# A change to a kernel

A Trainium2 kernel in raw Bass. Each change is traced through the code before it is run; then its result is given, and at the end why.

## The inputs

From the reference program:

~~~python
kernel_name = 'mk_seq_preln_d1_jaxref_r8_a8cc95'
~~~

The reference program's inputs, by name, type and shape:

~~~text
L0_attn_x: float32 [1, 2048, 256]
L0_attn_w_qkv: float32 [384, 256]
L0_attn_w_proj: float32 [256, 256]
L0_attn_q_gain: float32 [16]
L0_ffn_w_router: float32 [256, 8]
L0_ffn_w1: float32 [8, 256, 176]
L0_ffn_w2: float32 [8, 176, 256]
L0_ffn_w3: float32 [8, 256, 176]
L0_ffn_ws1: float32 [256, 352]
L0_ffn_ws2: float32 [352, 256]
L0_ffn_ws3: float32 [256, 352]
~~~

## The kernel

This version passes the check below. Parts that the changes do not touch are left out, as marked.

~~~python
from contextlib import ExitStack
import numpy as np
import concourse.bass as bass
from concourse import mybir
ALU = mybir.AluOpType
ACT = mybir.ActivationFunctionType
AX = mybir.AxisListType.X
F32 = mybir.dt.float32
F32R = mybir.dt.float32r
BF16 = mybir.dt.bfloat16
I32 = mybir.dt.int32
P = 128
T = 2048
D = 256
KD = D // P
NT = T // P
CH = 512
TPC = CH // P
NC = T // CH
NH, NKV, HD = 16, 4, 16
HPG = NH // NKV
# ... lines 22 to 28 stand in the diff
E, F, FS = 8, 176, 352
FH = F // 2
UP = 2 * F
SH = -(-FS // P)
FLAT = NC * SH
TILES = (2 * T - E) // P + E
NYO = 4
SPARE = TILES - 2 * T // P
ROWS = E * T + SPARE * P
PADS = 15
ID, WEIGHT = D, D + 1
ROW = D + 2
# ... lines 41 to 43 left out
SMALL_STEPS = 11
EXP_LOW, EXP_HIGH = -80.0, 70.0
NPB = 4
NSB = 3
LAG = 2
# ... lines 49 to 71 stand in the diff
    1: [("out", 1, 3)], 4: [("out", 0, 0)], 5: [("step", 0, 0)], 6: [("step", 1, 0)], 8: [("step", 2, 0)],
    9: [("step", 3, 0)], 12: [("out", 0, 1)], 14: [("step", 4, 0)], 15: [("step", 5, 0)], 16: [("step", 0, 1)],
# ... lines 74 to 80 left out
    (2, 0): [("step", 2, 3), ("step", 3, 3)], (4, 0): [("step", 4, 3), ("step", 5, 3)],
    (5, 0): [("step", 7, 2), ("step", 6, 3)], (6, 1): [("step", 7, 3)],
# ... lines 83 to 91 stand in the diff
FLAT_FIRST = (NC - 1) * SH
LOW_ON_DVE = range(4, FLAT)
def shared_rows(m):
    return P if m < SH - 1 else FS - (SH - 1) * P
def first_col(u):
    j, kt = UNITS[u]
    return max(0, kt - TPC * j) * P
def on_diagonal(u):
    j, kt = UNITS[u]
    return kt >= TPC * j
def build(nc, x, w_qkv, w_proj, q_gain, w_router, w1, w2, w3, ws1, ws2_in, ws3, rope_cos, rope_sin, out):
    x_t = x.rearrange("a (t p) d -> (a p) t d", p=P)
    out_t = out.rearrange("a (t p) d -> (a p) t d", p=P)
    with ExitStack() as ctx:
        def sb(name, shape, dt, where=ctx):
            return where.enter_context(nc.sbuf_tensor(name, shape, dt))
        def sem(name):
            return ctx.enter_context(nc.semaphore(name))
        ident = sb("ident", [P, P], F32)
# ... lines 111 to 124 left out
        sel_b = sb("sel_b", [P, TPC + 1, E], BF16)
# ... lines 126 to 136 left out
        sm = sb("sm", [P, 5, NT * HS], F32)
        x_aff = sb("x_aff", [P, 2, NT], F32)
        y_sb = sb("y_sb", [P, NT, D], F32)
        v_sb = sb("v_sb", [P, NT, VW], F32)
# ... lines 141 to 144 left out
        qk = sb("qk", [P, 2, PAIRS + 1, T], F32R, attn)
# ... lines 146 to 175 left out
        sb("hold_parity", [P, (PAIRS + 1) * T], F32)
        prep = ExitStack()
        qkv = sb("qkv", [P, NT, QKV], F32, prep)
# ... lines 179 to 187 stand in the diff
        parts = sb("parts", [P, NSPLIT, 2, PIECE_COLS], F32R, split)
        split.close()
        part1 = sb("part1", [P, QKV * D // P], BF16, prep)
        part2 = sb("part2", [P, QKV * D // P + QKV * D // P // GROUP], BF16, prep)
        xT_hi = sb("xT_hi", [P, 2, KD, CH], F32R, prep)
        xT_lo = sb("xT_lo", [P, 2, KD, CH], F32R, prep)
        tern = sb("tern", [P, 2, 3, D], BF16, prep)
        wload = sb("wload", [P, 2, 3, D], F32, prep)
        wb_proj = sb("wb_proj", [P, 2 * D], BF16, prep)
        cos_sb = sb("cos_sb", [P, NT, HD], F32, prep)
        sin_sb = sb("sin_sb", [P, NT, HD], F32, prep)
# ... lines 199 to 205 stand in the diff
        prep.close()
        x2T = sb("x2T", [P, NC, 2, KD, CH], F32R)
# ... lines 208 to 212 left out
        ws2 = sb("ws2", [P, 2, SH, D], F32R)
# ... lines 214 to 217 left out
        ps = ctx.enter_context(nc.psum_tensor("ps", [P, 8, CH], F32))
        O_BANK, X_BANK = 6, 7
# ... lines 220 to 223 left out
        ld_raw = [sem(f"ld_raw{i}") for i in range(NRAW)]
# ... lines 225 to 227 left out
        ld_ws = sem("ld_ws")
# ... lines 229 to 232 left out
        consts = sem("consts")
        small_done = sem("small_done")
# ... lines 235 to 240 left out
        ternT = sem("ternT")
        wT_ready = sem("wT_ready")
        aff_ready = sem("aff_ready")
        xn_ready = sem("xn_ready")
        xT_psum = sem("xT_psum")
        xT_hi_ready = sem("xT_hi_ready")
# ... lines 247 to 253 stand in the diff
        s_ready = sem("s_ready")
        exp_done = sem("exp_done")
# ... lines 256 to 266 left out
        zeroed = sem("zeroed")
        copied_pool = sem("copied_pool")
        copied_act = sem("copied_act")
        padded = sem("padded")
# ... lines 271 to 298 left out
        rows_d = nc.dram_tensor("rows_by_expert", (ROWS, ROW), F32, kind="Internal").ap()
        w13_d = nc.dram_tensor("w13_parts", (P, 2, KD, E, UP), F32, kind="Internal").ap()
        ws_d = nc.dram_tensor("ws_parts", (P, 2, KD, 2, FS), F32, kind="Internal").ap()
# ... lines 302 to 307 stand in the diff
            after_attention = use - X_LAST - len(ORDER) + uses(AFTER)
            return O_BANK if after_attention > 1 and after_attention % 2 == 0 else X_BANK
        def line(ap):
            return ap.rearrange("p t h d -> p (t h d)")
# ... lines 312 to 316 left out
        def pieces_of(n):
            kind, *at = PIECES[n]
            if kind == "shared":
                k, = at
                rows = slice(k * P, (k + 1) * P)
# ... lines 322 to 326 left out
            if kind == "up":
                w, k, half = at
# ... lines 329 to 349 left out
        def _(sp):
# ... lines 351 to 354 left out
            sp.dma_start(gain[:], q_gain.partition_broadcast(P)).then_inc(ld_small, 16)
            sp.dma_start(wr_f[:], w_router.rearrange("(k p) e -> p k e", p=P)).then_inc(ld_small, 16)
# ... lines 357 to 371 stand in the diff
                for r, at, shape, src, _ in pieces_of(n):
                    sp.dma_start(shaped(raw[0:r, n % NRAW, at:at + size_of(shape)], shape), src
                                 ).then_inc(ld_raw[n % NRAW], 16)
            def store_parts(n):
                sp.wait_ge(split_done, n + 1)
                for r, at, shape, _, to in pieces_of(n):
# ... lines 378 to 391 stand in the diff
            sp.dma_start(res[:], x_t[:, 0:TPC, :]).then_inc(ld_res, 16)
            sp.wait_ge(x_free, X_LAST)
            sp.dma_start(ws[:].bitcast(F32), ws_d).then_inc(ld_ws, 16)
            sp.dma_start(ws2[:].bitcast(F32)[:, :, 0:SH - 1], ws2_d[:, :, 0:SH - 1]).then_inc(ld_ws, 16)
            last_rows = shared_rows(SH - 1)
            sp.dma_start(ws2[0:last_rows].bitcast(F32)[:, :, SH - 1], ws2_d[0:last_rows, :, SH - 1]).then_inc(ld_ws, 16)
            sp.wait_ge(x_free, step_use(3, 0))
            sp.dma_start(res[:], x_t[:, TPC:2 * TPC, :]).then_inc(ld_res, 16)
            for part in range(2):
                sp.dma_start(w13[:, part].bitcast(F32), w13_d[:, part]).then_inc(ld_w13, 16)
            for j in range(2, NC):
                sp.wait_ge(x_free, step_use(3, j - 1))
                sp.dma_start(res[:], x_t[:, j * TPC:(j + 1) * TPC, :]).then_inc(ld_res, 16)
            sp.wait_ge(pv_done, NPB + NU * NKV)
# ... lines 406 to 409 left out
            for i in range(TILES):
                row = nc.sync.value_load(tile_r[0:1, i:i + 1], min_val=0, max_val=ROWS - P)
# ... lines 412 to 414 left out
                sp.dma_start(xg[:, i % NXG, :], rows_d[bass.ds(row, P), :]).then_inc(ld_xg[i % NXG], 16)
# ... lines 416 to 426 left out
        def _(pool):
            nc.gpsimd.memset(ident[:], 0.0).then_inc(consts, 1)
# ... lines 429 to 440 stand in the diff
                                        pattern=[[-1, P]], channel_multiplier=1).then_inc(consts, 1)
            for t, keep in ((below, ALU.is_gt), (upto, ALU.is_ge)):
                nc.gpsimd.affine_select(out=t[:], in_=t[:], compare_op=keep, fill=0.0, base=0,
# ... lines 444 to 450 stand in the diff
                pool.wait_ge(consts, numbered + 2)
                nc.gpsimd.tensor_copy(to, ints[:, 0:n]).then_inc(consts, 1)
                pool.wait_ge(consts, numbered + 3)
                numbered += 2
            assert numbered == CONSTS - 2
            nc.gpsimd.tensor_copy(reach[:], bases[:]).then_inc(consts, 1)
            pool.wait_ge(ld_small, 64)
            steps = {"n": 0}
            def small(ins):
                steps["n"] += 1
                ins.then_inc(small_done, 1)
                pool.wait_ge(small_done, steps["n"])
            G = nc.gpsimd
            bound, minus, over = small_w[:, 0, :], small_w[:, 1, :], small_w[:, 2, :]
            small(G.tensor_scalar(bound, gain[:], float(HD), 0.0, ALU.mult, ALU.max))
            small(G.tensor_scalar(minus, gain[:], -float(HD), 0.0, ALU.mult, ALU.max))
            small(G.tensor_tensor(bound, bound, minus, ALU.add))
            small(G.tensor_scalar(over, bound, -2.0, (EXP_HIGH - EXP_LOW) / SCALE, ALU.mult, ALU.add))
# ... lines 469 to 479 stand in the diff
                    ins = nc.gpsimd.tensor_scalar(x_sb[:, t, :], x_sb[:, t, :], x_aff[:, 0, t:t + 1],
                                                  x_aff[:, 1, t:t + 1], ALU.mult, ALU.add)
                ins.then_inc(xn_ready, 1)
            def mask(g, u):
                pool.wait_ge(exp_done, NSB + 2 * NU * g + 2 * (u + 1))
                pool.sem_inc(pool_passed, 1)
                c0 = first_col(u)
                t = prob[:, u % NPB, :, c0:c0 + P]
                nc.gpsimd.affine_select(out=t, in_=t, compare_op=ALU.is_ge, fill=0.0, base=0,
                                        pattern=[[0, HPG], [1, P]], channel_multiplier=-1).then_inc(mask_done, 1)
            def split_piece(n):
                pool.wait_ge(ld_raw[n % NRAW], raw_loaded(n))
                if n >= NSPLIT:
                    pool.wait_ge(st_parts[n % NSPLIT], parts_stored(n - NSPLIT))
                for r, at, shape, _, _ in pieces_of(n):
                    a, hi, lo = (t[0:r, at:at + size_of(shape)] for t in (
                        raw[:, n % NRAW], parts[:, n % NSPLIT, 0], parts[:, n % NSPLIT, 1]))
                    nc.gpsimd.tensor_copy(hi, a).then_inc(split_step, 1)
# ... lines 498 to 522 left out
            def send_rows(j, part):
                if part == 0:
                    pool.wait_ge(padded, 16 * (ROWS // (PADS * P)))
# ... lines 526 to 552 left out
            def hidden_low(n):
# ... lines 554 to 557 left out
                nc.gpsimd.tensor_tensor(hid_lo[0:r, n % 2, :], hid[0:r, n % 2, :], hid_hi[0:r, n % 2, :].bitcast(F32),
                                        ALU.subtract).then_inc(hid_lo_pool, 1)
# ... lines 560 to 571 left out
        def _(act):
# ... lines 573 to 578 left out
            def high_part_x(c):
                act.wait_ge(xT_psum, c + 1)
# ... lines 581 to 583 left out
            def take_qkv(c):
                for t in range(TPC * c, TPC * (c + 1)):
                    act.wait_ge(qkv_psum, t + 1)
                    nc.scalar.copy(qkv[:, t, :], ps[:, 4 + t % 3, 0:QKV]).then_inc(qkv_ready, 1)
            def magnitude_and_sign(n, size):
                wb, mag, sign = weight_parts(n, size)
# ... lines 590 to 595 stand in the diff
            act.wait_ge(ternT, 1)
            nc.scalar.copy(wqT[:].rearrange("p k c -> p (k c)"), xb[:, 0:KD * QKV]).then_inc(wT_ready, 1)
            take_qkv(0)
            high_part_x(1)
# ... lines 600 to 605 stand in the diff
                c0 = first_col(u)
                for hf in range(2):
                    n = 2 * u + hf
                    act.wait_ge(s_ready, 2 * NU * g + n + 1)
                    if hf == 0:
                        act.wait_ge(pv_done, NU * g + u + 1)
                    b = 2 * (n % NSB)
                    nc.scalar.activation(prob[:, u % NPB, 2 * hf:2 * hf + 2, c0:CH], ps[:, b:b + 2, c0:CH],
                                         ACT.Exp, scale=SCALE).then_inc(exp_done, 1)
# ... lines 615 to 628 left out
                nc.scalar.activation(sc[:, 1], sc[:, 0], ACT.Exp, scale=-1.0).then_inc(score_ready, 1)
            def steps(events):
# ... lines 631 to 637 stand in the diff
                exps(NKV - 1, u)
                steps(LAST_GROUP.get(u - 2, ()))
# ... lines 640 to 655 left out
            act.wait_ge(pv_done, NPB + NU * NKV)
# ... lines 657 to 698 left out
        def _(dve):
            chain = {"n": 0, "base": 0}
            def link(ins):
                chain["n"] += 1
                ins.then_inc(vseq, 1)
                dve.wait_ge(vseq, chain["base"] + chain["n"])
# ... lines 705 to 721 left out
            def round_weights(n, rows):
                dve.wait_ge(ld_w[n], 16)
                wb, _, _ = weight_parts(n, rows * D)
                V.tensor_copy(wb, wload[:, n, 0:rows, :].rearrange("p r d -> p (r d)")).then_inc(wb_ready, 1)
            def group_scales(n, rows):
                gr, size = rows * D // GROUP, rows * D
# ... lines 728 to 735 left out
                link(V.tensor_single_scalar(low, scale_b, 257.0 / 512.0, ALU.mult))
            def ternary(n, rows):
# ... lines 738 to 744 stand in the diff
                    c = slice(g * GROUP, (g + 1) * GROUP)
                    ins = V.scalar_tensor_tensor(val[:, c], mag[:, c], low[:, g:g + 1], sign[:, c], ALU.is_gt, ALU.mult)
# ... lines 747 to 752 left out
                V.tensor_tensor(wt, wb, diff, ALU.add).then_inc(tern_ready, 1)
# ... lines 754 to 759 left out
            def affine_x(c0, c1):
                t0, t1 = TPC * c0, TPC * c1
# ... lines 762 to 776 left out
            group_scales(0, QKV // P)
            ternary(0, QKV // P)
            low_part_x(0)
# ... lines 780 to 841 stand in the diff
                              ).then_inc(v_ready, 1)
            def copy_output(g, j):
                dve.wait_ge(pv_done, NPB + NU * g + LAST_OF[j] + 1)
                V.tensor_copy(o_sb[:], ps[:, O_BANK, :]).then_inc(o_copied, 1)
            def take_output(g, j):
                next_use()
                o = ps[:, X_BANK, :].rearrange("p (t h d) -> p t h d", t=TPC, h=HPG)
                link(V.reciprocal(rec[:], o[:, :, :, HD]))
                for t in range(TPC):
                    ins = V.tensor_tensor(
                        y_sb[:, TPC * j + t, bass.ds(g * HPG * HD, HPG * HD)].rearrange("p (h d) -> p h d", d=HD),
                        o[:, t, :, 0:HD], rec[:, t, :].unsqueeze(2).broadcast_to([P, HPG, HD]), ALU.mult)
                ins.then_inc(x_free, 1)
            def output(g, j):
                copy_output(g, j)
# ... lines 857 to 903 stand in the diff
                take_output(g - 1, NC - 1)
                output(g, 0)
# ... lines 906 to 917 stand in the diff
            def rows_of(j):
                return y_sb[:, j * TPC:(j + 1) * TPC, :]
            RMS, LN = slice(TPC, 2 * TPC), slice(0, TPC)
            def row_stats(j, where):
                if where is RMS:
                    dve.wait_ge(x_free, X_LAST + ORDER.index(("out", 0, j)) + 1)
# ... lines 924 to 937 left out
            def low_part(n, j):
                bank = next_bank()
                if n < 2:
                    dve.wait_ge(yT_hi_ready, 2 * j + n + 1)
                    hi, lo = yT_hi[:, n, :], yT_lo[:, n, :]
                else:
                    dve.wait_ge(x2T_hi_ready, 2 * j + n - 3)
                    hi, lo = x2T_hi[j][:, n - 4, :], x2T_lo[j][:, n - 4, :]
                V.tensor_tensor(lo, ps[:, bank, :], hi.bitcast(F32), ALU.subtract).then_inc(x_free, 1)
            def add_residual(n, j):
# ... lines 948 to 950 left out
                t0 = 2 * (n - 2)
# ... lines 952 to 954 left out
                if n == 3:
                    link(ins)
                    dve.sem_inc(x_free, 1)
                else:
                    ins.then_inc(x_free, 1)
# ... lines 960 to 967 left out
            def logits(j):
# ... lines 969 to 971 left out
                dve.sem_inc(x_free, 1)
                dve.sem_inc(logit_ready, 1)
            def choose(j):
# ... lines 975 to 986 left out
                V.tensor_single_scalar(sel_b[:, 0:TPC, :], rank, 1.5, ALU.is_lt).then_inc(sel_ready, 1)
# ... lines 988 to 995 left out
            def place(j):
                bank = next_bank()
                got = ps[:, bank, 0:(TPC + 1) * E].rearrange("p (t e) -> p t e", e=E)
                at = sc[:, 3]
# ... lines 1000 to 1006 left out
                dve.sem_inc(x_free, 1)
            def list_tiles():
# ... lines 1009 to 1019 left out
                past = wide[:, 0:TILES * E].rearrange("p (i e) -> p i e", e=E)
# ... lines 1021 to 1037 left out
            def hidden_low(n):
# ... lines 1039 to 1041 left out
                V.tensor_tensor(hid_lo[0:r, n % 2, :], hid[0:r, n % 2, :], hid_hi[0:r, n % 2, :].bitcast(F32),
                                ALU.subtract).then_inc(hid_lo_dve, 1)
# ... lines 1044 to 1134 left out
            def tile_hidden(i):
                dve.wait_ge(sil2_ready, i + 1)
                V.scalar_tensor_tensor(hid2[:, i % 2, :], sil2[:, i % 2, :], xg[:, i % NXG, WEIGHT:WEIGHT + 1],
                                       ps[:, i % 2, F:UP], ALU.mult, ALU.mult).then_inc(hid2_ready, 1)
# ... lines 1139 to 1143 left out
            def tile_out(i):
# ... lines 1145 to 1147 left out
                V.tensor_tensor(yo[:, i % NYO, :], ps[:, 4 + i % 2, 0:D], yl[:, i % 2, :], ALU.add).then_inc(yo_ready, 1)
# ... lines 1149 to 1177 left out
        def _(pe):
            M = nc.tensor.matmul
            pe.sem_inc(exp_done, NSB)
            pe.sem_inc(pv_done, NPB)
            pe.sem_inc(o_copied, 1)
            pe.wait_ge(consts, CONSTS)
            def turn_ternary(n, rows):
                pe.wait_ge(tern_ready, n + 1)
                for k in range(KD):
                    for r in range(rows):
                        o = (k * rows + r) * P
                        ins = nc.tensor.transpose(xb[:, o:o + P], tern[:, n, r, k * P:(k + 1) * P], ident_b[:])
                return ins
            def turn_x(c):
                pe.wait_ge(xn_ready, c + 1)
                if c >= 2:
                    pe.wait_ge(xT_lo_ready, c - 1)
                for k in range(KD):
                    for t in range(TPC):
                        ins = nc.tensor.transpose(ps[:, 2 * (c % 2) + k, t * P:(t + 1) * P],
                                                  x_sb[:, TPC * c + t, k * P:(k + 1) * P], ident[:])
                ins.then_inc(xT_psum, 1)
            def project(c):
                pe.wait_ge(xT_hi_ready, c + 1)
                pe.wait_ge(xT_lo_ready, c + 1)
                if c == 0:
                    pe.wait_ge(wT_ready, 1)
                for t in range(TPC * c, TPC * (c + 1)):
                    if t >= 3:
                        pe.wait_ge(qkv_ready, t - 2)
                    n = 0
                    for part in (xT_hi, xT_lo):
                        for k in range(KD):
                            o = (t % TPC) * P
                            ins = M(ps[:, 4 + t % 3, 0:QKV], part[:, c % 2, k, o:o + P], wqT[:, k, :],
# ... lines 1213 to 1244 stand in the diff
                for hf in range(2):
# ... lines 1246 to 1253 stand in the diff
                    ins.then_inc(s_ready, 1)
            diagonal = [u for u in range(NU) if on_diagonal(u)]
            def times_values(g, u):
                j, kt = UNITS[u]
# ... lines 1258 to 1262 left out
                if on_diagonal(u):
                    pe.wait_ge(mask_done, len(diagonal) * g + diagonal.index(u) + 1)
                else:
                    pe.wait_ge(exp_done, NSB + 2 * NU * g + 2 * (u + 1))
# ... lines 1267 to 1281 left out
            def step(n, j):
# ... lines 1283 to 1286 left out
                pe.wait_ge(x_free, use - (2 if use > X_LAST + len(ORDER) - uses(AFTER) + 1 else 1))
                if n in (0, 1):
                    if n == 0:
                        pe.wait_ge(x_free, X_LAST + ORDER.index(("out", 0, j)) + 1)
                    turn_half(bank, y_sb[:, TPC * j:TPC * (j + 1), :], n)
                elif n in (2, 3):
                    if n == 2:
                        pe.wait_ge(x_free, step_use(1, j))
# ... lines 1295 to 1306 left out
                elif n == 6:
                    pe.wait_ge(x_free, step_use(5, j))
# ... lines 1309 to 1327 left out
            def exchange(g, schedule, q, parts_next):
                for kind, *args in schedule.get(q, ()):
                    if kind == "out":
# ... lines 1331 to 1340 stand in the diff
                        turn_ternary(1, D // P).then_inc(x_full, 1)
                    else:
                        step(*args)
            def attend(g, schedule, following, parts_next=None):
# ... lines 1345 to 1362 stand in the diff
            assert xuse["n"] == X_MID
            for g in range(1, NKV - 1):
                xuse["base"], xuse["n"] = X_MID + (g - 1) * uses(MID_GROUP), 0
                attend(g, MID_GROUP, True, NC + 1 + g)
# ... lines 1367 to 1370 left out
            def up(n):
                j, m = divmod(n, SH)
                r = shared_rows(m)
                if m == 0:
                    pe.wait_ge(x2T_hi_ready, 2 * j + 2)
                    pe.wait_ge(x_free, step_use(5, j))
# ... lines 1377 to 1379 left out
                for w, done, free in ((0, h1_ready, sil_ready), (1, h3_ready, hid_ready)):
# ... lines 1381 to 1388 left out
                    ins.then_inc(done, 1)
# ... lines 1390 to 1414 left out
            pe.wait_ge(exp_done, NSB + 2 * NU * NKV)
# ... lines 1416 to 1491 left out
def kernel(**inputs):
# ... lines 1493 to 1495 left out
    arrays, args = {}, {}
    def give(name, a):
        a = np.ascontiguousarray(a)
        arrays[f"in_{name}"] = a
        args[name] = nc.dram_tensor(f"in_{name}", a.shape, mybir.dt.from_np(a.dtype), kind="ExternalInput").ap()
    for name, key in _INS.items():
        give(name, inputs[key])
    cos, sin = rope_tables()
    give("rope_cos", cos)
    give("rope_sin", sin)
    args["out"] = nc.dram_tensor("out", (1, T, D), F32, kind="ExternalOutput").ap()
# ... lines 1507 to 1510 left out
~~~

## The check

Each version is built for the chip and then run in the instruction-level simulator with its race detector on. The run must end, and the outputs must be finite and agree with the reference within bounds. A version can fail by a data race, a semaphore race, a deadlock, NaN or inf, wrong values, a read of memory that it has not written, or a refusal by the build. The simulator fills memory that was never written with NaN and refuses most reads of bytes that still belong to an earlier tile.

## Change 1, to the kernel above

~~~diff
--- before.py
+++ after.py
@@ -22,7 +22,6 @@
 QKV = (NH + 2 * NKV) * HD
 HS = HPG + 1
 SLOT = 64
-KR = 3 * HD + 2
 PAIRS = HPG // 2
 VW = 32
 GROUP = 128
@@ -49,23 +48,23 @@
 UNITS = [(j, kt) for j in range(NC) for kt in range(TPC * (j + 1))]
 NU = len(UNITS)
 LAST_OF = [max(u for u, (c, _) in enumerate(UNITS) if c == j) for j in range(NC)]
-RPC = 3
-ROUNDS = RPC * NC
+ROUNDS = NC
+QKD = (HS + 1) * HD
+HI, LO = 0, 1
+Q_PARTS, K_PARTS = (HI, LO, HI), (HI, HI, LO)
+MOVES = 2 * len(Q_PARTS) + len(K_PARTS)
+K_BY_ACT = 2
 PIECES = [("shared", k) for k in range(KD)] + [("shared down",)]
 PIECES += [("up", w, k, half) for w in range(2) for k in range(KD) for half in range(2)]
 PIECES += [("down", h, pair) for h in range(2) for pair in range(E // 2)]
 PIECE_COLS = 3 * D
 NRAW, NSPLIT = 3, 2
-CONSTS = 25
+CONSTS = 24
 NXG = 8
-NEXT_ROUNDS = {26 + r: [("round", 1, r)] for r in range(ROUNDS - 2)}
-NEXT_ROUNDS[NU - 1] = [("round", 1, r) for r in (ROUNDS - 2, ROUNDS - 1)]
+NEXT_ROUNDS = {26 + 2 * r: [("round", 1, r)] for r in range(ROUNDS)}
 FIRST_GROUP = {
-    0: [("round", 0, 3)], 1: [("round", 0, 4), ("round", 0, 5)], 4: [("out", 0, 0)],
-    8: [("round", 0, 6), ("round", 0, 7)], 9: [("round", 0, 8)], 12: [("out", 0, 1)],
-    15: [("round", 0, 9)], 16: [("round", 0, 10)], 17: [("round", 0, 11)], 24: [("out", 0, 2)],
-    **{31 + r: [("round", 1, r)] for r in range(ROUNDS - 4)},
-    NU - 1: [("weights",)] + [("round", 1, r) for r in range(ROUNDS - 4, ROUNDS)],
+    0: [("round", 0, 1)], 4: [("out", 0, 0)], 8: [("round", 0, 2)], 12: [("out", 0, 1)], 16: [("round", 0, 3)],
+    24: [("out", 0, 2)], **{30 + 2 * r: [("round", 1, r)] for r in range(ROUNDS)}, NU - 1: [("weights",)],
 }
 MID_GROUP = {1: [("out", 1, 3)], 4: [("out", 0, 0)], 12: [("out", 0, 1)], 24: [("out", 0, 2)], **NEXT_ROUNDS}
 LAST_GROUP = {
@@ -83,9 +82,17 @@
 }
 def uses(schedule):
     return sum(len(v) for v in schedule.values())
-X_FIRST = RPC
+X_FIRST = 1
 X_MID = X_FIRST + uses(FIRST_GROUP)
 X_LAST = X_MID + (NKV - 2) * uses(MID_GROUP)
+def round_use(g, c):
+    if g == 0 and c == 0:
+        return 1
+    schedule, base = (FIRST_GROUP, X_FIRST) if g < 2 else (MID_GROUP, X_MID + (g - 2) * uses(MID_GROUP))
+    before = [v for u in sorted(schedule) for v in schedule[u]]
+    return base + before.index(("round", min(g, 1), c)) + 1
+def moved(g, c):
+    return 16 * (MOVES + (2 if c == 0 else 0)) * (g + 1) - (16 * len(K_PARTS) if c < K_BY_ACT else 0)
 ORDER = [v for u in sorted(LAST_GROUP) for v in LAST_GROUP[u]] + [v for u in sorted(AFTER) for v in AFTER[u]]
 EXP_AT = {19: 0, 31: 1}
 SPLIT_AT = {3: 1, 11: 3, 23: 6}
@@ -179,9 +186,9 @@
         over = ExitStack()
         x_sb = sb("x_sb", [P, NT, D], F32, over)
         over.close()
-        stack = sb("stack", [P, NT, 2 * (PAIRS + 1), SLOT], F32, prep)
+        qT = sb("qT", [P, 2, T], F32R, prep)
         wk_a = sb("wk_a", [P, NT, HS, HD], F32, prep)
-        wk_b = sb("wk_b", [P, NT, HS, HD], F32, prep)
+        wk_b = sb("wk_b", [P, NT, HS + 1, HD], F32, prep)
         wk_c = sb("wk_c", [P, NT, HS, HD], F32, prep)
         split = ExitStack()
         raw = sb("raw", [P, NRAW, PIECE_COLS], F32, split)
@@ -199,7 +206,8 @@
         gain = sb("gain", [P, NH], F32, prep)
         shift = sb("shift", [P, NH], F32, prep)
         small_w = sb("small_w", [P, 3, NH], F32, prep)
-        shift_parts = sb("shift_parts", [P, NH, 2], F32, prep)
+        shift_rows = sb("shift_rows", [P, NH, HD], F32, prep)
+        shT = sb("shT", [P, 2, P], F32R, prep)
         wqT = sb("wqT", [P, KD, QKV], F32R, prep)
         pads = sb("pads", [P, 1, ROW], F32, prep)
         pad_ids = sb("pad_ids", [P, ROWS // P, 1], I32, prep)
@@ -247,7 +255,13 @@
         xT_lo_ready = sem("xT_lo_ready")
         qkv_psum = sem("qkv_psum")
         qkv_ready = sem("qkv_ready")
-        stack_ready = sem("stack_ready")
+        rot_ready = sem("rot_ready")
+        shift_psum = sem("shift_psum")
+        shift_ready = sem("shift_ready")
+        ones_ready = sem("ones_ready")
+        hi_taken = sem("hi_taken")
+        ld_qk = [sem(f"ld_qk{c}") for c in range(NC)]
+        ld_first_k = [sem(f"ld_first_k{c}") for c in range(K_BY_ACT)]
         x_full = sem("x_full")
         x_free = sem("x_free")
         v_ready = sem("v_ready")
@@ -302,6 +316,18 @@
         ws2_d = nc.dram_tensor("ws2_parts", (P, 2, SH, D), F32, kind="Internal").ap()
         w2_d = nc.dram_tensor("w2_parts_d", (FH, 2, E, 2, D), F32, kind="Internal").ap()
         pair_d = nc.dram_tensor("pair_out", (2 * T + ROWS, D), F32, kind="Internal").ap()
+        qk_f, qT_f, shT_f = (t[:].bitcast(F32) for t in (qk, qT, shT))
+        def move_q(queue, g, c, hf, want, done):
+            cs = slice(c * CH, (c + 1) * CH)
+            for n, part in enumerate(Q_PARTS):
+                if part == want:
+                    queue.dma_start(qk_f[n:P:4, (g + 1) % 2, hf, cs],
+                                    qT_f[2 * HD * hf:2 * HD * (hf + 1), part, cs]).then_inc(done, 16)
+        def move_k(queue, g, c, want, done):
+            cs = slice(c * CH, (c + 1) * CH)
+            for n, part in enumerate(K_PARTS):
+                if part == want:
+                    queue.dma_start(qk_f[n:P:4, (g + 1) % 2, PAIRS, cs], qT_f[HPG * HD:QKD, part, cs]).then_inc(done, 16)
         def step_use(n, j):
             return X_LAST + ORDER.index(("step", n, j)) + 1
         def bank_of(use):
@@ -357,15 +383,27 @@
             sp.dma_start(cos_sb[:], rope_cos.rearrange("(t p) d -> p t d", p=P)).then_inc(ld_small, 16)
             sp.dma_start(sin_sb[:], rope_sin.rearrange("(t p) d -> p t d", p=P)).then_inc(ld_small, 16)
             sp.dma_start(wload[:, 1, 0:2, :], w_proj.rearrange("(r p) d -> p r d", p=P)).then_inc(ld_w[1], 16)
-            sp.wait_ge(consts, CONSTS)
-            for b in range(ROWS // (PADS * P)):
-                sp.dma_start(rows_d[b * PADS * P:(b + 1) * PADS * P, :].rearrange("(k p) c -> p k c", p=P),
-                             pads[:].broadcast_to([P, PADS, ROW])).then_inc(zeroed, 16)
-            sp.wait_ge(zeroed, 16 * (ROWS // (PADS * P)))
-            for b in range(ROWS // (PADS * P)):
-                sp.dma_start(rows_d[b * PADS * P:(b + 1) * PADS * P, ID:ID + 1].rearrange("(k p) c -> p k c", p=P),
-                             pad_ids[:, b * PADS:(b + 1) * PADS, :].bitcast(F32),
-                             allow_slow_non_contiguous=True).then_inc(padded, 16)
+            def move_shifts(g):
+                for hf in range(2):
+                    half, row = divmod((2 * g + hf) * 2 * HD, P)
+                    sp.dma_start(qk_f[3:P:4, (g + 1) % 2, hf, :].rearrange("p (a c) -> p a c", c=P),
+                                 shT_f[row:row + 2 * HD, half, :].unsqueeze(1).broadcast_to([2 * HD, T // P, P])
+                                 ).then_inc(ld_qk[0], 16)
+            def move(g, c):
+                if g == 0 and c == 0:
+                    move_shifts(g)
+                for want, ready, at in ((HI, hi_taken, NC * g + c + 1), (LO, x_free, round_use(g, c))):
+                    sp.wait_ge(ready, at)
+                    for hf in range(2):
+                        move_q(sp, g, c, hf, want, ld_qk[c])
+                    if g > 0 or c >= K_BY_ACT:
+                        move_k(sp, g, c, want, ld_qk[c])
+                if g > 0 and c == 0:
+                    move_shifts(g)
+            def clear_rows(b0, b1):
+                for b in range(b0, b1):
+                    sp.dma_start(rows_d[b * PADS * P:(b + 1) * PADS * P, :].rearrange("(k p) c -> p k c", p=P),
+                                 pads[:].broadcast_to([P, PADS, ROW])).then_inc(zeroed, 16)
             def load_raw(n):
                 if n >= NRAW:
                     sp.wait_ge(split_done, n - NRAW + 1)
@@ -378,14 +416,46 @@
                     for part in range(2):
                         sp.dma_start(to[part], shaped(parts_f[0:r, n % NSPLIT, part, at:at + size_of(shape)], shape)
                                      ).then_inc(st_parts[n % NSPLIT], 16)
+            def next_piece(n):
+                if n + NRAW - 1 < len(PIECES):
+                    load_raw(n + NRAW - 1)
+                store_parts(n)
+            def number_pads(b):
+                sp.dma_start(rows_d[b * PADS * P:(b + 1) * PADS * P, ID:ID + 1].rearrange("(k p) c -> p k c", p=P),
+                             pad_ids[:, b * PADS:(b + 1) * PADS, :].bitcast(F32),
+                             allow_slow_non_contiguous=True).then_inc(padded, 16)
             parts_f = parts[:].bitcast(F32)
+            blocks = ROWS // (PADS * P)
+            assert len(PIECES) == 10 + blocks
+            sp.wait_ge(ones_ready, 2)
+            sp.wait_ge(shift_ready, 1)
+            for c in range(NC):
+                move(0, c)
+            sp.wait_ge(consts, CONSTS)
+            clear_rows(0, 4)
+            for c in range(NC):
+                move(1, c)
+            clear_rows(4, 7)
             sp.wait_ge(s_ready, 2 * NU + 2 * (LAG + 1))
             for n in range(NRAW - 1):
                 load_raw(n)
-            for n in range(len(PIECES)):
-                if n + NRAW - 1 < len(PIECES):
-                    load_raw(n + NRAW - 1)
-                store_parts(n)
+            clear_rows(7, blocks)
+            for n in range(4):
+                next_piece(n)
+            for c in range(NC):
+                move(2, c)
+                if c < NC - 1:
+                    next_piece(4 + 2 * c)
+                    next_piece(5 + 2 * c)
+            sp.wait_ge(zeroed, 16 * blocks)
+            for n in range(10, 14):
+                next_piece(n)
+                number_pads(n - 10)
+            for c in range(NC):
+                move(3, c)
+                for n in range(14 + 2 * c, min(16 + 2 * c, len(PIECES))):
+                    next_piece(n)
+                    number_pads(n - 10)
             for b in range(NSPLIT):
                 sp.wait_ge(st_parts[b], parts_stored(len(range(b, len(PIECES), NSPLIT)) * NSPLIT - NSPLIT + b))
             sp.wait_ge(s_ready, 2 * NU * (NKV - 1))
@@ -429,12 +499,9 @@
             nc.gpsimd.memset(ident_b[:], 0.0).then_inc(consts, 1)
             for t in (below, upto, before_b, ones_b):
                 nc.gpsimd.memset(t[:], 1.0).then_inc(consts, 1)
-            for t in (v_sb, sel_b, pads):
+            for t in (v_sb, sel_b, pads, shift_rows):
                 nc.gpsimd.memset(t[:], 0.0).then_inc(consts, 1)
-            past = NT * D // (2 * (PAIRS + 1) * SLOT)
-            nc.gpsimd.memset(stack[:, past, HPG:, KR:SLOT], 0.0).then_inc(consts, 1)
-            nc.gpsimd.memset(stack[:, past + 1:, :, KR:SLOT], 0.0).then_inc(consts, 1)
-            pool.wait_ge(consts, 11)
+            pool.wait_ge(consts, 10)
             nc.gpsimd.memset(v_sb[:, :, HD:HD + 1], 1.0).then_inc(consts, 1)
             for t in (ident, ident_b):
                 nc.gpsimd.affine_select(out=t[:], in_=t[:], compare_op=ALU.not_equal, fill=1.0, base=0,
@@ -444,7 +511,7 @@
                                         pattern=[[1, E], [-1, E]], channel_multiplier=0).then_inc(consts, 1)
             nc.gpsimd.affine_select(out=before_b[:], in_=before_b[:], compare_op=ALU.is_gt, fill=0.0, base=0,
                                     pattern=[[1, P]], channel_multiplier=-1).then_inc(consts, 1)
-            numbered = 17
+            numbered = 16
             nc.gpsimd.iota(pad_ids[:, :, 0], pattern=[[P, ROWS // P]], base=2 * T, channel_multiplier=1).then_inc(consts, 1)
             for to, n, step in ((levels[:], NT, P), (numbers[:], TILES, 1), (bases[:], E, T)):
                 nc.gpsimd.iota(ints[:, 0:n], pattern=[[step, n]], base=0, channel_multiplier=0).then_inc(consts, 1)
@@ -469,11 +536,13 @@
             small(G.tensor_scalar(over, over, 0.0, -1.0, ALU.max, ALU.mult))
             small(G.tensor_scalar(over, over, EXP_HIGH / SCALE, 0.0, ALU.add, ALU.max))
             small(G.tensor_tensor(shift[:], over, bound, ALU.subtract))
-            small(G.tensor_copy(shift_parts[:, :, 0].bitcast(F32R), shift[:]))
-            small(G.tensor_tensor(shift_parts[:, :, 1], shift[:], shift_parts[:, :, 0], ALU.subtract))
+            small(G.tensor_copy(shift_rows[:, :, 0].bitcast(F32R), shift[:]))
+            small(G.tensor_tensor(shift_rows[:, :, 1], shift[:], shift_rows[:, :, 0], ALU.subtract))
             small(G.tensor_copy(wr[:, :, 0, :], wr_f[:]))
             small(G.tensor_tensor(wr[:, :, 1, :], wr_f[:], wr[:, :, 0, :].bitcast(F32), ALU.subtract))
             assert steps["n"] == SMALL_STEPS
+            for par in range(2):
+                nc.gpsimd.memset(qk[:, par, PAIRS, :].bitcast(F32), 1.0).then_inc(ones_ready, 1)
             pool.wait_ge(aff_ready, NC)
             for c in range(1, NC):
                 for t in range(TPC * c, TPC * (c + 1)):
@@ -590,6 +659,11 @@
                 act.wait_ge(wb_ready, n + 1)
                 nc.scalar.activation(mag, wb, ACT.Abs).then_inc(sign_ready, 1)
                 nc.scalar.activation(sign, wb, ACT.Sign).then_inc(sign_ready, 1)
+            def first_keys(c):
+                act.wait_ge(hi_taken, c + 1)
+                move_k(nc.scalar, 0, c, HI, ld_first_k[c])
+                act.wait_ge(x_free, round_use(0, c))
+                move_k(nc.scalar, 0, c, LO, ld_first_k[c])
             magnitude_and_sign(0, QKV * D // P)
             normalise()
             high_part_x(0)
@@ -600,6 +674,9 @@
             for c in range(1, NC):
                 if c + 1 < NC:
                     high_part_x(c + 1)
+                if c == 1:
+                    act.wait_ge(ones_ready, 2)
+                    first_keys(0)
                 take_qkv(c)
             magnitude_and_sign(1, D * D // P)
             def exps(g, u):
@@ -631,7 +708,11 @@
                 for kind, *args in events:
                     if kind == "step" and args[0] in (0, 1, 4, 5):
                         high_part(*args)
-            with act.Fori(0, NKV - 1) as g:
+            for u in range(NU):
+                if u == TPC:
+                    first_keys(1)
+                exps(0, u)
+            with act.Fori(1, NKV - 1) as g:
                 for u in range(NU):
                     exps(g, u)
             for u in range(NU):
@@ -738,7 +819,7 @@
                 gr, size = rows * D // GROUP, rows * D
                 wb, mag, sign = weight_parts(n, size)
                 wt = tern[:, n, 0:rows, :].rearrange("p r d -> p (r d)")
-                val, diff = line(wk_b[:])[:, 0:size], part2[:, 0:size]
+                val, diff = line(wk_c[:])[:, 0:size], part2[:, 0:size]
                 low, scale_f = sm[:, 2, 0:gr], sm[:, 1, 0:gr]
                 dve.wait_ge(sign_ready, 2 * n + 2)
                 for g in range(gr):
@@ -780,62 +861,57 @@
             statistics_x(1, NC)
             affine_x(1, NC)
             half = HD // 2
-            def norm_qk(g, t0, t1):
+            def columns_qk(g, t0, t1):
+                q = qkv[:, t0:t1, bass.ds(g * HPG * HD, HPG * HD)].rearrange("p t (h d) -> p t h d", d=HD)
+                return q, qkv[:, t0:t1, bass.ds(g * HD + NH * HD, HD)]
+            def squares_qk(g, t0, t1):
                 nt = t1 - t0
-                q = qkv[:, t0:t1, bass.ds(g * HPG * HD, HPG * HD)].rearrange("p t (h d) -> p t h d", d=HD)
-                k = qkv[:, t0:t1, bass.ds(g * HD + NH * HD, HD)]
-                a, b = wk_a[:, t0:t1], wk_b[:, t0:t1]
+                q, k = columns_qk(g, t0, t1)
+                a = wk_a[:, t0:t1]
                 V.tensor_tensor(a[:, :, 0:HPG, :], q, q, ALU.mult)
                 link(V.tensor_tensor(a[:, :, HPG, :], k, k, ALU.mult))
-                n = nt * HS
-                link(V.tensor_reduce(sm[:, 4, 0:n], a.rearrange("p t h d -> p (t h) d"), AX, ALU.add))
+                link(V.tensor_reduce(sm[:, 4, 0:nt * HS], a.rearrange("p t h d -> p (t h) d"), AX, ALU.add))
+            def scale_qk(g, t0, t1):
+                nt, n = t1 - t0, (t1 - t0) * HS
+                q, k = columns_qk(g, t0, t1)
+                b = wk_b[:, t0:t1]
                 rs = rsqrt(n, sm[:, 4, 0:n], 1.0 / HD, RMS_EPS).rearrange("p (t h) -> p t h", h=HS)
                 gq = gain[:, bass.ds(g * HPG, HPG)].unsqueeze(1).broadcast_to([P, nt, HPG])
                 link(V.tensor_tensor(rs[:, :, 0:HPG], rs[:, :, 0:HPG], gq, ALU.mult))
                 V.tensor_tensor(b[:, :, 0:HPG, :], q, rs[:, :, 0:HPG].unsqueeze(3).broadcast_to([P, nt, HPG, HD]),
                                 ALU.mult)
                 link(V.tensor_tensor(b[:, :, HPG, :], k, rs[:, :, HPG:HS].broadcast_to([P, nt, HD]), ALU.mult))
+            def norm_qk(g, t0, t1):
+                squares_qk(g, t0, t1)
+                scale_qk(g, t0, t1)
             def rotate(t0, t1):
                 nt = t1 - t0
                 a, b, c = wk_a[:, t0:t1], wk_b[:, t0:t1], wk_c[:, t0:t1]
-                flat = lambda ap: ap.rearrange("p t h d -> p (t h d)")
+                flat = lambda ap: ap.rearrange("p t h d -> p t (h d)")
                 cos = cos_sb[:, t0:t1].unsqueeze(2).broadcast_to([P, nt, HS, HD])
-                V.tensor_tensor(a, b, cos, ALU.mult)
+                V.tensor_tensor(a, b[:, :, 0:HS], cos, ALU.mult)
                 for to, frm in ((0, half), (half, 0)):
                     sin = sin_sb[:, t0:t1, to:to + half].unsqueeze(2).broadcast_to([P, nt, HS, half])
-                    ins = V.tensor_tensor(c[:, :, :, to:to + half], b[:, :, :, frm:frm + half], sin, ALU.mult)
+                    ins = V.tensor_tensor(c[:, :, :, to:to + half], b[:, :, 0:HS, frm:frm + half], sin, ALU.mult)
                 link(ins)
-                link(V.tensor_tensor(flat(b), flat(a), flat(c), ALU.add))
-            def split(g, t0, t1):
-                nt = t1 - t0
-                q, k = wk_b[:, t0:t1, 0:HPG, :], wk_b[:, t0:t1, HPG, :]
-                to = stack[:, t0:t1]
-                if isinstance(g, int) and g == 0:
-                    dve.wait_ge(xT_psum, 2 if t0 == 0 else NC)
-                    V.memset(to[:, :, HPG:, KR - 2:KR], 1.0)
-                V.tensor_copy(to[:, :, 0:HPG, 0:HD].bitcast(F32R), q)
-                for d in range(2):
-                    ins = V.tensor_copy(
-                        to[:, :, HPG + d, 0:2 * HD].bitcast(F32R).rearrange("p t (a c) -> p t a c", c=HD),
-                        k.unsqueeze(2).broadcast_to([P, nt, 2, HD]))
-                link(ins)
-                V.tensor_copy(to[:, :, 0:HPG, 2 * HD:3 * HD], to[:, :, 0:HPG, 0:HD])
-                V.tensor_tensor(to[:, :, 0:HPG, HD:2 * HD], q, to[:, :, 0:HPG, 0:HD], ALU.subtract)
-                for d in range(2):
-                    V.tensor_tensor(to[:, :, HPG + d, 2 * HD:3 * HD], k, to[:, :, HPG + d, 0:HD], ALU.subtract)
-                s = shift_parts[:, bass.ds(g * HPG, HPG), :].unsqueeze(1).broadcast_to([P, nt, HPG, 2])
-                V.tensor_copy(to[:, :, 0:HPG, KR - 2:KR], s).then_inc(stack_ready, 1)
+                V.tensor_tensor(flat(b[:, :, 0:HPG]), flat(a[:, :, 0:HPG]), flat(c[:, :, 0:HPG]), ALU.add)
+                twice = lambda ap: ap[:, :, HPG, :].unsqueeze(2).broadcast_to([P, nt, 2, HD])
+                link(V.tensor_tensor(b[:, :, HPG:, :], twice(a), twice(c), ALU.add))
+                dve.sem_inc(rot_ready, 1)
             xuse = {"base": 0, "n": 0}
             def next_use():
                 xuse["n"] += 1
                 dve.wait_ge(x_full, xuse["base"] + xuse["n"])
-            def take_rounds(par, r0, r1):
-                for r in range(r0, r1):
-                    next_use()
-                    c, i = r // RPC, r % RPC
-                    to = slice(c * CH, (c + 1) * CH)
-                    V.tensor_copy(qk[:, bass.ds(par, 1), i, to].rearrange("p a c -> p (a c)"),
-                                  ps[:, X_BANK, :]).then_inc(x_free, 1)
+            def take_round(g, c):
+                next_use()
+                if not (isinstance(g, int) and g == 0):
+                    dve.wait_ge(ld_qk[c], moved(g - 1, c))
+                    if c < K_BY_ACT:
+                        dve.wait_ge(ld_first_k[c], 16 * len(K_PARTS))
+                hi, lo = (qT[0:QKD, part, c * CH:(c + 1) * CH] for part in range(2))
+                link(V.tensor_copy(hi, ps[0:QKD, X_BANK, :]))
+                dve.sem_inc(hi_taken, 1)
+                V.tensor_tensor(lo, ps[0:QKD, X_BANK, :], hi.bitcast(F32), ALU.subtract).then_inc(x_free, 1)
             def values(g):
                 dve.wait_ge(pv_done, NPB + NU * g)
                 V.tensor_copy(v_sb[:, :, 0:HD], qkv[:, :, bass.ds(g * HD + (NH + NKV) * HD, HD)]
@@ -857,47 +933,46 @@
                 take_output(g, j)
             dve.wait_ge(consts, CONSTS)
             dve.wait_ge(ld_small, 64)
+            dve.wait_ge(shift_psum, 1)
+            V.tensor_copy(shT[:], ps[:, X_BANK, 0:2 * P].rearrange("p (a c) -> p a c", c=P)).then_inc(shift_ready, 1)
             dve.wait_ge(qkv_ready, TPC)
             norm_qk(0, 0, TPC)
+            rotate(0, TPC)
             low_part_x(1)
+            take_round(0, 0)
             low_part_x(2)
             round_weights(1, D // P)
-            rotate(0, TPC)
-            dve.wait_ge(small_done, SMALL_STEPS)
-            split(0, 0, TPC)
+            dve.wait_ge(qkv_ready, 2 * TPC)
+            squares_qk(0, TPC, 2 * TPC)
             low_part_x(3)
-            dve.wait_ge(qkv_ready, 2 * TPC)
-            norm_qk(0, TPC, 2 * TPC)
-            take_rounds(1, 0, RPC)
+            scale_qk(0, TPC, 2 * TPC)
             dve.wait_ge(qkv_ready, NT)
             values(0)
+            rotate(TPC, 2 * TPC)
+            squares_qk(0, 2 * TPC, NT)
             for c in range(1, NC):
+                take_round(0, c)
                 if c == 1:
-                    rotate(TPC * c, TPC * (c + 1))
-                split(0, TPC * c, TPC * (c + 1))
-                take_rounds(1, RPC * c, RPC * (c + 1))
-                if c == 1:
-                    norm_qk(0, 2 * TPC, 3 * TPC)
-                    output(0, 0)
+                    copy_output(0, 0)
+                    scale_qk(0, 2 * TPC, NT)
+                    take_output(0, 0)
                 if c == 2:
-                    norm_qk(0, 3 * TPC, NT)
                     output(0, 1)
                 if c < NC - 1:
                     rotate(TPC * (c + 1), TPC * (c + 2))
             norm_qk(1, 0, NT)
             output(0, NC - 2)
             rotate(0, NT)
-            split(1, 0, NT)
             group_scales(1, D // P)
             ternary(1, D // P)
-            take_rounds(0, 0, ROUNDS - 4)
+            for c in range(NC):
+                take_round(1, c)
             copy_output(0, NC - 1)
             values(1)
             next_use()
             V.tensor_copy(wpT[:].rearrange("p k c -> p (k c)"), xb[:, 0:KD * D]).then_inc(x_free, 1)
-            take_rounds(0, ROUNDS - 4, ROUNDS)
             assert xuse["n"] == X_MID, xuse
-            PER_GROUP = 23
+            PER_GROUP = 26
             with dve.Fori(1, NKV - 1) as g:
                 looped(g - 1, PER_GROUP)
                 xuse["base"], xuse["n"] = X_MID + (g - 1) * uses(MID_GROUP), 0
@@ -906,12 +981,11 @@
                 norm_qk(g + 1, 0, NT)
                 output(g, 1)
                 rotate(0, NT)
-                split(g + 1, 0, NT)
                 output(g, 2)
-                take_rounds(g % 2, 0, ROUNDS - 2)
+                for c in range(NC):
+                    take_round(g + 1, c)
                 copy_output(g, NC - 1)
                 values(g + 1)
-                take_rounds(g % 2, ROUNDS - 2, ROUNDS)
                 assert xuse["n"] == uses(MID_GROUP)
                 loop_ends(NKV - 2, PER_GROUP)
             xuse["base"], xuse["n"] = X_LAST, 0
@@ -1213,32 +1287,38 @@
                                     start=(n == 0), stop=(n == 2 * KD - 1))
                             n += 1
                     ins.then_inc(qkv_psum, 1)
-            turn_x(0)
-            turn_ternary(0, QKV // P).then_inc(ternT, 1)
-            project(0)
-            turn_x(1)
-            for c in range(1, NC):
-                if c + 1 < NC:
-                    turn_x(c + 1)
-                project(c)
-            pe.wait_ge(qkv_ready, NT)
             xuse = {"base": 0, "n": 0}
             def next_use():
                 pe.wait_ge(x_free, xuse["base"] + xuse["n"])
                 xuse["n"] += 1
-            def turn_round(r, parts):
-                pe.wait_ge(stack_ready, parts)
-                if not (isinstance(xuse["base"], int) and xuse["base"] + xuse["n"] == 0):
+            def turn_round(c, parts):
+                pe.wait_ge(rot_ready, parts)
+                if isinstance(xuse["base"], int) and xuse["base"] + xuse["n"] == 0:
+                    pe.wait_ge(shift_ready, 1)
+                    xuse["n"] += 1
+                else:
                     next_use()
-                else:
-                    xuse["n"] += 1
-                    pe.wait_ge(wT_ready, 1)
-                c, i = r // RPC, r % RPC
                 for t in range(TPC):
-                    ins = nc.tensor.transpose(ps[:, X_BANK, t * P:(t + 1) * P],
-                                              stack[:, TPC * c + t, 2 * i:2 * i + 2, :].rearrange("p s c -> p (s c)"),
-                                              ident[:])
+                    ins = nc.tensor.transpose(ps[0:QKD, X_BANK, t * P:(t + 1) * P],
+                                              wk_b[:, TPC * c + t, :, :].rearrange("p h d -> p (h d)"), ident[:])
                 ins.then_inc(x_full, 1)
+            turn_x(0)
+            turn_ternary(0, QKV // P).then_inc(ternT, 1)
+            project(0)
+            pe.wait_ge(small_done, SMALL_STEPS)
+            for half in range(2):
+                ins = nc.tensor.transpose(ps[:, X_BANK, half * P:(half + 1) * P],
+                                          shift_rows[:].rearrange("p h d -> p (h d)")[:, half * P:(half + 1) * P],
+                                          ident[:])
+            ins.then_inc(shift_psum, 1)
+            turn_x(1)
+            turn_x(2)
+            turn_round(0, 1)
+            project(1)
+            turn_x(3)
+            project(2)
+            project(3)
+            pe.wait_ge(qkv_ready, NT)
             def scores(g, u, par):
                 j, kt = UNITS[u]
                 c0 = first_col(u)
@@ -1246,8 +1326,12 @@
                     n = 2 * u + hf
                     prev = n - NSB if n >= NSB else [q - 2 * NU for q in range(2 * NU) if q % NSB == n][-1]
                     pe.wait_ge(exp_done, NSB + 2 * NU * g + prev + 1)
+                    if hf == 0 and kt == 0:
+                        pe.wait_ge(ld_qk[j], moved(g, j))
+                        if g == 0 and j < K_BY_ACT:
+                            pe.wait_ge(ld_first_k[j], 16 * len(K_PARTS))
                     for h in range(2):
-                        rows = slice(SLOT * h, SLOT * h + KR)
+                        rows = slice(SLOT * h, SLOT * (h + 1))
                         ins = M(ps[:, 2 * (n % NSB) + h, c0:CH], qk[rows, par, PAIRS, kt * P:(kt + 1) * P],
                                 qk[rows, par, hf, j * CH + c0:(j + 1) * CH], start=True, stop=True,
                                 tile_position=(SLOT * h, 0))
@@ -1331,10 +1415,8 @@
                         turn_output(g - args[0], args[1])
                     elif kind == "round" and args[0] == 1:
                         turn_round(args[1], parts_next)
-                        if args[1] == RPC - 1:
-                            xuse["first chunk"] = xuse["n"]
                     elif kind == "round":
-                        turn_round(args[1], 1 + args[1] // RPC)
+                        turn_round(args[1], 1 + args[1])
                     elif kind == "weights":
                         pe.wait_ge(tern_ready, 2)
                         next_use()
@@ -1345,18 +1427,11 @@
                 for q in range(NU):
                     u = q + LAG
                     if u < NU:
-                        if isinstance(g, int) and g == 0 and UNITS[u][1] == 0 and UNITS[u][0] > 0:
-                            pe.wait_ge(x_free, xuse["base"] + xuse["n"])
                         scores(g, u, (g + 1) % 2)
                     elif following:
-                        if u == NU:
-                            pe.wait_ge(x_free, xuse["base"] + xuse["first chunk"])
                         scores(g + 1, u - NU, g % 2)
                     times_values(g, q)
                     exchange(g, schedule, q, parts_next)
-            for r in range(RPC):
-                turn_round(r, 1)
-            pe.wait_ge(x_free, RPC)
             for u in range(LAG):
                 scores(0, u, 1)
             attend(0, FIRST_GROUP, True, NC + 1)
~~~

### Trace

1. Hunks in order.
   - Constants: `KR` goes. `ROUNDS = NC`, `QKD = 96`, `MOVES = 9`, `K_BY_ACT = 2` and `CONSTS = 24` appear, with new schedules for X_BANK uses.
   - `X_FIRST = 1`, plus `round_use` and `moved`.
   - Buffers: `stack` is replaced by `qT` [P,2,T], `wk_b` gains a sixth head, and `shift_rows` and `shT` are new.
   - Semaphores: `rot_ready`, `shift_psum`, `shift_ready`, `ones_ready`, `hi_taken`, `ld_qk[4]`, `ld_first_k[2]`.
   - `move_q`/`move_k` DMA from `qT` to every fourth partition of `qk`.
   - SP: moves, row clears, pieces and pad numbers are interleaved.
   - Pool: memset list, `shift_rows`, ones in `qk`.
   - ACT: `first_keys`, with group 0 peeled.
   - DVE: ternary scratch moves to `wk_c`, norm is split in two, `take_round` is new, `PER_GROUP = 26`.
   - PE: new prologue, `turn_round`, waits in `scores`, 64-row contraction.

2. Row mapping. `wk_b` flattens to 96 columns: q heads in 0-63, k in 64-79, k again in 80-95. `move_q` sends rows 32hf..32hf+31 to partitions n, n+4, ..., so head 2hf fills partitions 0-63 and the next head 64-127. n=0,1,2 pair q (HI,LO,HI) with k (HI,HI,LO). n=3 pairs the shift rows with the ones. `divmod((2*g+hf)*32, 128)` for g=3, hf=1 gives half 1, row 96, the last 32 of 256. The sum equals the old one. The partition step is in dim 0 of a DMA, and the Trainium skill's DMA page rules out only later dims stepping partitions.

3. Pool constants. Memsets: 2+4+4 = 10, matching `pool.wait_ge(consts, 10)`. Then `v_sb` 11, identities 13, `below`/`upto` 15, `before_b` 16. The pad iota makes 17, three pairs make 23, and `reach` makes 24. The assert needs 16+6 = 22 = CONSTS-2. Small steps remain 11.

4. `ld_qk` counts. (g=0,c=0): 6 q moves and 2 shifts, 8*16 = 128; `moved` = 176-48 = 128. (1,0): 11 more DMAs, 304; 352-48 = 304. (0,1): 96 = 144-48. (2,3): 432 = 3*144. Can a later group's increments fill an earlier wait? DVE waits `ld_qk[c] >= moved(g-1, c)` before `hi_taken`, and SP waits `hi_taken` before the next moves. That closes it.

5. Does `qT` overwrite live `x_sb`? Both start after `qkv` and both are 16 KiB. `take_round(0,0)` writes hi over x tiles 0,1 and lo over tiles 8,9. PE issues `turn_x(1)`, `turn_x(2)`, then `turn_round(0, 1)`. The skill's PSUM page says matmuls complete in order, so `x_full` >= 1 implies tiles 8-11 were read. Rounds 1-3 come after `turn_x(3)`. Safe.

6. X_BANK in the prologue. The `xb` weights are read by ACT, which increments `wT_ready`; `project(0)` waits on it before the shift transposes. DVE copies to `shT` after `shift_psum`, and `turn_round(0,1)` waits `shift_ready`. No collision.

7. Prologue deadlock? ACT at c=1 has issued `high_part_x(2)` and waits `ones_ready` 2, `hi_taken` 1 and `x_free` 1. DVE reaches `take_round(0,0)` after `low_part_x(1)`, which needs only `high_part_x(1)`. PE needs `xT_lo_ready` 1, x chunk 2 and `rot_ready` 1. All of these are supplied earlier.

8. First group. `uses(FIRST_GROUP)` = 11. PE order is round 1, out 0, round 2, out 1, round 3, out 2, four rounds, weights. DVE consumes in that order. `scores(0,4)` at q=2 needs `ld_first_k[1]`; ACT issues it after `exps(0,3)`, whose scores are issued at q=1. `rot_ready` is 4 after group 0 and 5 for round(1,·), which is NC+1. No cycle.

9. Loop links. Old: squares 2, scale 2, rotate 2, split 1, outputs 4, rsqrt r = 23, so r = 12. New: 2+2+2+4+12+4 rounds = 26. Matches. `g == 0` in PE's `scores` sees Python integers; `take_round` guards with `isinstance`.

10. `qk` parity. Moves of g+1 write the half last read by scores(g-1). They follow a PE transpose issued in attend(g), hence those scores are complete. Ones are ordered by `ones_ready` on SP and ACT.

11. SP pieces. ROWS = 17280, blocks = 9, pieces = 19 = 10+9. Pieces 0-3, 4-9, 10-13, 14-18 and pads 0-8 each appear once. `raw` loads begin after scores(1,2), issued after the `weights` use, so `tern` is dead.

12. What later overlays `qT`, which DMA now reads? After `prep.close()`, `x2T` takes 32 KiB from the start of `qkv` (24 KiB). `x2T[3]` therefore covers qT hi and the next allocation covers qT lo at 32-40 KiB.

13. The 32-40 KiB span. Lines 208-212 are left out, but `ws2` follows at 213, so `ws` (11 KiB) or the yT pair (8 KiB) plausibly stands there. Who orders move(3,3)'s read of qT lo before such a write? SP issues move(3,3), waits `st_parts`, `s_ready` 2*NU*3 and `x_free` X_LAST, then issues `sp.dma_start(ws[:].bitcast(F32), ws_d)`. None of these counts `ld_qk[3]`, and X_LAST is itself what released the move. The DMA page says two DMAs on one queue are not ordered. If yT lies there, ACT writes it after step(0,0) at q=5, while PE first waits `ld_qk[3]` for unit 24 at q=22. The old `stack` was read by PE transposes, which X_LAST did cover.

14. A second one of the kind: `number_pads` now reads `pad_ids`, about 93 KiB into prep, as late as among the moves of group 3. The `w13` load waits only `x_free`; the printed `padded` wait is on Pool in `send_rows`. Whether `w13` reaches that far depends on lines 208-212, left out.

15. Weighing. Arithmetic, counts, layout of rows and absence of a cycle hold. The weak place is the life of `qT` lo: its reader became an asynchronous DMA, while the releases of the memory after prep still count `x_free`. The overlay owner is not printed, so this is likely rather than certain. The forecast is a race between a last-group move and the write that reuses its source.

Verdict before the run: it fails with a data race (chance of passing: 44 in 100).

### Result

The version failed with a data race.

~~~text
RaceCondition: Single-core race (core 0)
WRITE(ws2) without proper synchronization with prior op READ(shT) that updates ld_qk0 to 640, but this WRITE only waited on ld_qk0 >= 480. Both are SDMA packets (numbered per (queue, engine) ring, over the whole run, in the order their producers registered them): prior is packets on HWDGE queue of SP (qSPDynamicHW) engines 0,1,2,3,4,5,6,7,8,9,10,11,12,13,14,15 (#196 on engine 0); current is packets on HWDGE queue of SP (qSPDynamicHW) engines 0,1,2,3,4,5,6,7,8,9,10,11,12,13,14,15 (#245 on engine 0): the two DMAs spray these bytes over their engines differently (or the simulator does not know wh [cut]
Prior Instruction I-306 :  SP DMACopy out=[dt.float32@qk_set+36864:[[49152, 32], [128, 16], [1, 128]]] in=[dt.float32@shT_set+16512:[[256, 32], [0, 16], [1, 128]]] queue=qSPDynamicHW mode=Copy oob_is_err=True cce_op=AluOpType.bypass single_packet=False ant_dge_precooked=False  update:S[ld_qk0]+=16
Current Instruction I-373 :  SP DMACopy out=[dt.float32@ws2_set:[[1536, 128], [768, 2], [1, 512]]] in=[dt.float32@ws2_parts_set:[[768, 256], [1, 1], [1, 512]]] queue=qSPDynamicHW mode=Copy oob_is_err=True cce_op=AluOpType.bypass single_packet=False ant_dge_precooked=False  update:S[ld_ws]+=16
~~~

## Trying a fix

The message, cut near its end, sets the `ws2` write against the prior read of `shT`: `move_shifts(3)`, `hf=0`, which raises `ld_qk0` to 640; `hf=1` makes 656. The 480 belongs to the writer: `take_round(3, 0)` on DVE waits for `moved(2, 0)`, and that reaches SP through `hi_taken`. `X_LAST` counts no completion of group 3's moves. Step 13 saw this gap for `qT`, not `shT`. The change's `move_shifts` line made the read a late DMA. A repair needs all four `ld_qk` totals on SP before the `ws` and `ws2` loads, plus `padded` for step 14's `pad_ids`. ACT and DVE likely reuse `qT` from `step(0, 0)` on, before PE waits for chunks 2 and 3; PE therefore needs the same waits there.

~~~diff
--- before.py
+++ after.py
@@ -462,4 +462,7 @@
             sp.dma_start(res[:], x_t[:, 0:TPC, :]).then_inc(ld_res, 16)
             sp.wait_ge(x_free, X_LAST)
+            for c in range(NC):
+                sp.wait_ge(ld_qk[c], moved(NKV - 1, c))
+            sp.wait_ge(padded, 16 * blocks)
             sp.dma_start(ws[:].bitcast(F32), ws_d).then_inc(ld_ws, 16)
             sp.dma_start(ws2[:].bitcast(F32)[:, :, 0:SH - 1], ws2_d[:, :, 0:SH - 1]).then_inc(ld_ws, 16)
@@ -1373,4 +1376,8 @@
                     if n == 0:
                         pe.wait_ge(x_free, X_LAST + ORDER.index(("out", 0, j)) + 1)
+                        if j == 0:
+                            for c in range(NC):
+                                pe.wait_ge(ld_qk[c], moved(NKV - 1, c))
+                            pe.wait_ge(padded, 16 * (ROWS // (PADS * P)))
                     turn_half(bank, y_sb[:, TPC * j:TPC * (j + 1), :], n)
                 elif n in (2, 3):
~~~

The totals 656, 528, 576 and 576 are the final values, so each wait counts every move; `padded` ends at 144. All those DMAs stand before the new waits in SP's order. PE's earlier wait could close a cycle only if the last pieces were split after unit 5 of the last group; `SPLIT_AT` likely finishes them in group 2. What remains is a hidden race with an overlay in the left-out lines, such as one on `parts`, which moved to lower addresses. Chance of passing: 77 in 100.

The patched version passed the check.

The run confirms that the reported race is gone; the patched version was not run on a chip. SP's wait on `ld_qk[0]` cures it: both reads of `shT` in group 3 count there. SP's waits on the other three `ld_qk` semaphores, the `padded` waits and the PE waits rest on guesses at left-out lines: more order than shown needed. So "A repair needs all four `ld_qk` totals" claims more than the message shows. With the PE waits, `step(0, 0)` no longer overlaps late moves. "each wait counts every move" is false: group 0's first `move_k` calls count on `ld_first_k`.

## Why change 1 failed

The Trainium skill's DMA page gives the rule: nothing orders DMAs across the engines that they are spread over, and only the full semaphore count says that a DMA is done. Within one ring a later packet's write does come after an earlier packet's read. That does not help here: the message says that the two DMAs spread these bytes over their engines differently, or that the simulator cannot tell. Before the change DVE copied the shifts from `shift_parts` before `stack_ready`, so `x_free` covered that read.

On a chip a late `shT` read would fetch expert weights as shifts. Piece stores lie between and are waited for; the engines they share are not settled. Harm is therefore unclear.

The trace in hindsight. The forecast was right, with the right mechanism but the wrong buffer. Step 13 decided it: SP's waits before the `ws` load carry no final `ld_qk` count. Step 15's "The weak place is the life of `qT` lo" is false as the reported place: it is `shT`. Step 13's "The DMA page says two DMAs on one queue are not ordered" is too broad: a write after an earlier read is ordered within one ring, and the gap is between engines. Step 12 asked only about `qT` and never about `shT`, the other new DMA source. Step 13's owner of 32-40 KiB was a guess over left-out lines, and so was the reach of `w13` in step 14. The patched version adds waits for both guesses, so its pass neither supports nor refutes them. Steps 4 and 9 hold as counted.

To carry over. When a buffer's last reader changes from an engine instruction to a DMA, list every such DMA source, small ones included, and check that whatever next overwrites its bytes is ordered after that read. It is so after the DMA's full count, waited for directly or through another engine, or where the read and the write of each byte are known to share a ring in that order.
